# A change to a kernel

A Trainium2 kernel in Tile for eight cores. Each change is traced through the code before it is run; then its result is given, and at the end why.

## The reference

~~~python
import numpy as np
import jax
import jax.numpy as jnp
def _softmax(x, axis=-1):
    return jax.nn.softmax(x, axis=axis)
def _gelu(x):
    return jax.nn.gelu(x, approximate=True)
def _silu(x):
    return jax.nn.silu(x)
def _sigmoid(x):
    return jax.nn.sigmoid(x)
def _layernorm(x, axis=-1, eps=1e-05):
    m = jnp.mean(x, axis=axis, keepdims=True)
    v = jnp.var(x, axis=axis, keepdims=True)
    return (x - m) / jnp.sqrt(v + eps)
def _scatter_add(tgt, idx, src, axis=0):
    return tgt.at[idx].add(src)
def _segment_sum(src, seg, n):
    return jax.ops.segment_sum(src, seg, n)
kernel_name = 'mk_seq_postln_d1_jaxref_r8_2de4f1'
def setup_float32(seed: int=0):
    np.random.seed(seed)
    _w = jnp.asarray
    def _L0_attn_setup():
        import jax, jax.numpy as jnp
        import numpy as np
        B, S, D = (8, 512, 128)
        H, DK, DV, L = (8, 64, 64, 32)
        key = jax.random.key(0)
        ks = jax.random.split(key, 6)
        x = jax.random.normal(ks[0], (B, S, D), dtype=jnp.float32)
        sd = 1.0 / np.sqrt(D)
        Wq = jax.random.normal(ks[1], (D, H * DK), dtype=jnp.float32) * sd
        Wk = jax.random.normal(ks[2], (D, H * DK), dtype=jnp.float32) * sd
        Wv = jax.random.normal(ks[3], (D, H * DV), dtype=jnp.float32) * sd
        betas = jax.random.normal(ks[4], (1, H, 1, DV), dtype=jnp.float32)
        Wo = jax.random.normal(ks[5], (H * DV, D), dtype=jnp.float32) * (1.0 / np.sqrt(H * DV))
        return {'x': x, 'Wq': Wq, 'Wk': Wk, 'Wv': Wv, 'betas': betas, 'Wo': Wo}
    _L0_attn_in = _L0_attn_setup()
    def _L0_ffn_setup():
        import jax, jax.numpy as jnp
        import numpy as np
        B, S, H, F, E = (4, 256, 128, 512, 8)
        key = jax.random.key(0)
        ks = jax.random.split(key, 8)
        s = 1.0 / np.sqrt(H)
        sf = 1.0 / np.sqrt(F)
        return {'x': jax.random.normal(ks[0], (B, S, H), jnp.float32), 'wr': jax.random.uniform(ks[1], (H, E), jnp.float32, -s, s), 'br': jax.random.uniform(ks[2], (E,), jnp.float32, -s, s), 'w1': jax.random.uniform(ks[3], (E, H, F), jnp.float32, -s, s), 'b1': jax.random.uniform(ks[4], (E, F), jnp.float32, -s, s), 'w2': jax.random.uniform(ks[5], (E, F, H), jnp.float32, -sf, sf), 'b2': jax.random.uniform(ks[6], (E, H), jnp.float32, -sf, sf)}
    _L0_ffn_in = _L0_ffn_setup()
    _d = {'L0_attn_x': _L0_attn_in['x'], 'L0_attn_Wq': _L0_attn_in['Wq'], 'L0_attn_Wk': _L0_attn_in['Wk'], 'L0_attn_Wv': _L0_attn_in['Wv'], 'L0_attn_betas': _L0_attn_in['betas'], 'L0_attn_Wo': _L0_attn_in['Wo'], 'L0_ffn_wr': _L0_ffn_in['wr'], 'L0_ffn_br': _L0_ffn_in['br'], 'L0_ffn_w1': _L0_ffn_in['w1'], 'L0_ffn_b1': _L0_ffn_in['b1'], 'L0_ffn_w2': _L0_ffn_in['w2'], 'L0_ffn_b2': _L0_ffn_in['b2']}
    _x0 = _d['L0_attn_x']
    _d['L0_attn_x'] = jax.random.normal(jax.random.fold_in(jax.random.key(0), 1), (1, 2048, 128), dtype=_x0.dtype)
    del _x0
    return _d
def reference_float32(L0_attn_x, L0_attn_Wq, L0_attn_Wk, L0_attn_Wv, L0_attn_betas, L0_attn_Wo, L0_ffn_wr, L0_ffn_br, L0_ffn_w1, L0_ffn_b1, L0_ffn_w2, L0_ffn_b2):
    def _L0_attn_ref(x, Wq, Wk, Wv, betas, Wo):
        import jax, jax.numpy as jnp
        import numpy as np
        B, S, D = (8, 512, 128)
        H, DK, DV, L = (8, 64, 64, 32)
        b, s, d = x.shape
        n_seq = s // L
        xs = x.reshape(b, n_seq, L, d)
        def proj(W, dh):
            p = xs @ W
            return p.reshape(b, n_seq, L, H, dh).transpose(1, 0, 3, 2, 4)
        q = proj(Wq, DK)
        k = proj(Wk, DK)
        v = proj(Wv, DV)
        scale = 1.0 / np.sqrt(DK)
        gate = jax.nn.sigmoid(betas)
        mem0 = jnp.zeros((b, H, DK, DV), dtype=x.dtype)
        z0 = jnp.ones((b, H, DK, 1), dtype=x.dtype) / DK
        def step(carry, inp):
            mem, z = carry
            q_s, k_s, v_s = inp
            sq = jax.nn.elu(q_s) + 1.0
            att_mem = sq @ mem / (sq @ z)
            sk = jax.nn.elu(k_s) + 1.0
            mem = mem + jnp.einsum('bhlk,bhlv->bhkv', sk, v_s)
            z = z + sk.sum(axis=-2, keepdims=True).transpose(0, 1, 3, 2)
            att_dot = jax.nn.softmax(jnp.einsum('bhik,bhjk->bhij', q_s, k_s) * scale, axis=-1)
            att = att_dot @ v_s
            att = gate * att_mem + (1.0 - gate) * att
            return ((mem, z), att)
        _, outs = jax.lax.scan(step, (mem0, z0), (q, k, v))
        out = outs.transpose(1, 0, 3, 2, 4).reshape(b, s, H * DV)
        return out @ Wo
    def _L0_ffn_ref(x, wr, br, w1, b1, w2, b2):
        import jax, jax.numpy as jnp
        import numpy as np
        B, S, H, F, E = (4, 256, 128, 512, 8)
        scores = jnp.einsum('bsh,he->bse', x, wr) + br
        expert_id = jnp.argmax(scores, axis=-1)
        h = jnp.einsum('bsh,ehf->ebsf', x, w1) + b1[:, None, None, :]
        h = jax.nn.gelu(h, approximate=False)
        y = jnp.einsum('ebsf,efh->ebsh', h, w2) + b2[:, None, None, :]
        one_hot = jax.nn.one_hot(expert_id, E, dtype=x.dtype)
        out = jnp.einsum('ebsh,bse->bsh', y, one_hot)
        return out
    x = L0_attn_x
    x = _layernorm(x + _L0_attn_ref(x, L0_attn_Wq, L0_attn_Wk, L0_attn_Wv, L0_attn_betas, L0_attn_Wo), axis=-1)
    x = _layernorm(x + _L0_ffn_ref(x, L0_ffn_wr, L0_ffn_br, L0_ffn_w1, L0_ffn_b1, L0_ffn_w2, L0_ffn_b2), axis=-1)
    return x
_drawn_inputs = setup_float32
def setup_float32(seed=0):
    import zlib
    import numpy as np
    out = dict(_drawn_inputs(seed))
    spreads = {}
    factors = {'L0_ffn_b1': 3.144}
    for name, (base, spread) in spreads.items():
        noise = np.random.default_rng([zlib.crc32(name.encode()), seed]).standard_normal(out[name].shape)
        drawn = base * np.exp(spread * noise) if base else spread * noise
        out[name] = jnp.asarray(drawn.astype(out[name].dtype))
    for name, factor in factors.items():
        out[name] = (out[name] * factor).astype(out[name].dtype)
    return out
def setup_inputs():
    return {k: jnp.asarray(v).astype(jnp.bfloat16) for k, v in setup_float32(0).items()}
def reference(**inputs):
    out = reference_float32(**{k: v.astype(jnp.float32) for k, v in inputs.items()})
    return jax.tree.map(lambda v: v.astype(jnp.bfloat16), out)
~~~

## The kernel

This version passes the check below.

~~~python
import numpy as np
import ml_dtypes
import concourse.bass as bass
from concourse import mybir
BF = mybir.dt.bfloat16
F32 = mybir.dt.float32
U32 = mybir.dt.uint32
AF = mybir.ActivationFunctionType
ALU = mybir.AluOpType
AX = mybir.AxisListType
def input_shard_spec():
    return {"L0_attn_x": (None, ("core_a", "core_b", "hbm"), None)}
CAP = 64
def _consts():
    p = np.arange(128)
    ident = np.eye(128, dtype=np.float32)
    cen = np.concatenate([ident - 1.0 / 128.0, np.zeros((128, 8), np.float32), np.full((128, 4), 1.0 / 128.0, np.float32)], axis=1)
    p4 = 4.0 ** np.arange(8)
    slots = (128.0 + np.arange(64))[None, :] * p4[:, None]
    slots[:, CAP:] = -1.0
    stab = np.broadcast_to(slots.reshape(1, 512), (128, 512))
    small = np.broadcast_to(np.concatenate([np.arange(8.0), p4, np.full(16, 128.0)])[None, :], (128, 32))
    lower = np.where(p[:, None] < p[None, :], 1.0, 0.0)
    blk = np.where(np.arange(8)[:, None] == np.arange(512)[None, :] // 64, 1.0, 0.0)
    z0 = np.zeros((128, 4, 65), np.float32)
    z0[:, :, 64] = 1.0 / 64.0
    win = np.zeros((128, 15, 128), np.float32)
    win[:, 8:] = ident[:, None, :]
    bf = ml_dtypes.bfloat16
    misc = np.concatenate([cen, z0.reshape(128, 260), small, lower], axis=1)
    return misc.astype(bf), stab.astype(bf), blk.astype(bf), win.reshape(128, 1920).astype(bf)
def kernel(tc, ins, outs):
    nc = tc.nc
    x, out = ins["L0_attn_x"], outs[0]
    c_misc, c_k, c_blk, c_win = _consts()
    d_misc = nc.inline_tensor(c_misc, name="cst_misc")
    d_k = nc.inline_tensor(c_k, name="cst_k")
    d_blk = nc.inline_tensor(c_blk, name="cst_blk")
    d_win = nc.inline_tensor(c_win, name="cst_win")
    PE = nc.tensor
    V = nc.vector
    S = nc.scalar
    G = nc.gpsimd
    SY = nc.sync
    with tc.sbuf_pool(name="sb", bufs=1) as sb, tc.psum_pool(name="ps", bufs=1) as ps, tc.manual_schedule():
        PS = ps.tile([128, 4096], F32, offset=0, name="PS")
        def R(b, c0, n):
            return PS[:, b * 512 + c0:b * 512 + c0 + n]
        def RB(b, c0, n):
            return R(b, c0, n // 2).bitcast(BF)
        def R2(b, c0, n):
            return PS[:, b * 512:b * 512 + 1024].rearrange("p (r f) -> p r f", r=2)[:, :, c0:c0 + n]
        def T(shape, name, dt=BF):
            return sb.tile(shape, dt, name=name)
        def T2(shape, name, dt=BF):
            return [sb.tile(shape, dt, name=f"{name}{t}") for t in range(2)]
        xt = T([128, 2, 128], "xt")
        wq = T([128, 512], "wq")
        wk = T([128, 512], "wk")
        wv = T([128, 512], "wv")
        wo = T([128, 4, 128], "wo")
        bet = T([128, 4], "bet")
        wr = T([128, 8], "wr")
        brb = T([128, 8], "brb")
        w1 = T([128, 8, 512], "w1")
        w2 = T([128, 8, 512], "w2")
        b1p = T([128, 512], "b1p")
        b2p = T([128, 128], "b2p")
        idt = T([128, 128], "idt")
        misc = T([128, 560], "misc")
        stab = T([128, 512], "stab")
        blk = T([128, 512], "blk")
        dg = T([128, 8, 128], "dg")
        ident = idt[:]
        cen = misc[:, 0:128]
        cmat = misc[:, 0:136]
        z0 = misc[:, 140:400]
        iota = misc[:, 400:408]
        p4 = misc[:, 408:416]
        base = misc[:, 416:424]
        lower = misc[:, 432:560]
        SY.dma_start(out=xt[:], in_=x[0].rearrange("(t p) f -> p t f", p=128))
        S.dma_start(out=wk[:], in_=ins["L0_attn_Wk"][:, :])
        S.dma_start(out=wv[:], in_=ins["L0_attn_Wv"][:, :])
        SY.dma_start(out=wq[:], in_=ins["L0_attn_Wq"][:, :])
        SY.dma_start(out=bet[:], in_=ins["L0_attn_betas"][0, :, 0, :].rearrange("(c r) d -> (r d) c", r=2))
        SY.dma_start(out=wo[:], in_=ins["L0_attn_Wo"][:, :].rearrange("(c p) f -> p c f", p=128))
        SY.dma_start(out=wr[:], in_=ins["L0_ffn_wr"][:, :])
        SY.dma_start(out=misc[:], in_=d_misc[:, :])
        S.preload_act_table_set("natural_log_exp_and_others")
        inv = T([128, 128], "inv")
        zer = T([128, 260], "zer")
        vg = T2([128, 8, 65], "vg")
        V.memset(inv[:], 1.0 / 128.0)
        ones = T([128, 128], "ones")
        V.memset(ones[:], 1.0)
        V.memset(zer[:], 0.0)
        for t in range(2):
            V.memset(vg[t][:, :, 64:65], 1.0)
        G.memset(idt[:], 0.0)
        G.affine_select(out=idt[:], in_=idt[:], pattern=[[-1, 128]], compare_op=ALU.not_equal, fill=1.0, base=0, channel_multiplier=1)
        pid = G.partition_id()
        G.dma_start(out=dg[:].rearrange("p a b -> p (a b)"), in_=d_win[:, bass.ds(pid * 128, 1024)])
        G.memset(b1p[:], 0.0)
        G.memset(b2p[:], 0.0)
        G.memset(blk[:], 0.0)
        SY.dma_start(out=stab[:], in_=d_k[:, :])
        SY.dma_start(out=blk[0:8, :], in_=d_blk[:, :])
        SY.dma_start(out=brb[:], in_=ins["L0_ffn_br"][:].partition_broadcast(128))
        SY.dma_start(out=b1p[0:8, :], in_=ins["L0_ffn_b1"][:, :])
        SY.dma_start(out=b2p[0:8, :], in_=ins["L0_ffn_b2"][:, :])
        w1d = ins["L0_ffn_w1"][:, :, :].rearrange("e d f -> d e f")
        w2d = ins["L0_ffn_w2"][:, :, :].rearrange("e (p c) h -> p e (c h)", c=4)
        ones4 = ones[:].unsqueeze(1).to_broadcast([128, 4, 128])
        def fill(b, n):
            for _ in range(n):
                PE.matmul(R(b, 0, 512).rearrange("p (a f) -> p a f", a=4), inv[:], ones4, start=True, stop=True)
        def warm(b, c0, k):
            for _ in range(k):
                PE.matmul(R(b, c0, 252).rearrange("p (a f) -> p a f", a=2), inv[:], ones[:, 0:126].unsqueeze(1).to_broadcast([128, 2, 126]), start=False, stop=False, skip_group_check=True)
        def addone(b):
            PE.matmul(R(b, 0, 512).rearrange("p (a f) -> p a f", a=4), inv[:], ones4, start=True, stop=False, skip_group_check=True)
        TK = [slice(0, 128), slice(128, 256)]
        def f4(ap):
            return ap.rearrange("p (a f) -> p a f", a=4)
        fill(7, 2)
        addone(2)
        addone(3)
        for t in range(2):
            PE.transpose(RB(0, 64 * t, 128), xt[:, t, :], ident)
        xT = T([128, 256], "xT")
        V.tensor_copy(xT[:], RB(0, 0, 256))
        sk = T2([128, 512], "sk")
        ek = T2([128, 512], "ek")
        for t in range(2):
            PE.matmul(R(2 + t, 0, 512), xT[:, TK[t]], wk[:], start=False, stop=True, skip_group_check=True)
        for t in range(2):
            PE.matmul(R(4 + t, 0, 512), xT[:, TK[t]], wv[:], start=True, stop=True)
        def v3(t):
            return R(4 + t, 0, 512).rearrange("p (h d) -> p h d", h=8)
        for t in range(2):
            S.activation(ek[t][:], R(2 + t, 0, 512), AF.Exp, bias=-1.0)
            V.scalar_tensor_tensor(sk[t][:], ek[t][:], 1.0, R(2 + t, 0, 512), ALU.min, ALU.max)
        for t in range(2):
            S.activation(vg[t][:, :, 0:64], v3(t), AF.Copy)
        kT = T2([128, 4, 128], "kT")
        qT = T2([128, 4, 128], "qT")
        eq = T2([128, 4, 128], "eq")
        sqT = T2([128, 4, 128], "sqT")
        def proj_k(t):
            for pr in range(4):
                PE.matmul(R(1, pr * 128, 128), wk[:, pr * 128:pr * 128 + 128], xT[:, TK[t]], start=True, stop=True)
        def proj_q(t):
            addone(t)
            for pr in range(4):
                PE.matmul(R(t, pr * 128, 128), wq[:, pr * 128:pr * 128 + 128], xT[:, TK[t]], start=False, stop=(pr == 3), skip_group_check=True)
        def copy_k(t):
            if t == 0:
                V.tensor_copy(kT[t][:], f4(R(1, 0, 512)))
            else:
                S.activation(kT[t][:], f4(R(1, 0, 512)), AF.Copy)
        def copy_q(t):
            S.activation(qT[t][:], f4(R(t, 0, 512)), AF.Copy, bias=-1.0)
        def exp_q(t):
            S.activation(eq[t][:], f4(R(t, 0, 512)), AF.Exp, bias=-1.0)
        def sq(t):
            V.scalar_tensor_tensor(sqT[t][:], eq[t][:], 1.0, f4(R(t, 0, 512)), ALU.min, ALU.max)
        proj_k(0)
        proj_q(0)
        copy_k(0)
        copy_q(0)
        exp_q(0)
        gt2 = T([128, 2, 4], "gt2", F32)
        gate = gt2[:, 0]
        gat1 = gt2[:, 1]
        clo = T([128, 8], "clo")
        woT = T([128, 4, 128], "woT")
        wof = T([128, 4, 128], "wof", F32)
        wsm = T([128, 4, 9], "wsm", F32)
        woat = T([128, 2, 4, 136], "woat")
        wolt = T([128, 2, 4, 8], "wolt")
        grt = T([128, 2, 4, 8], "grt", F32)
        woa = [woat[:, 0], woat[:, 1]]
        wol = [wolt[:, 0], wolt[:, 1]]
        def gates():
            S.activation(gate, bet[:], AF.Exp, scale=-1.0)
        def gates2(i):
            if i == 0:
                V.tensor_scalar(gate, gate, 1.0, None, ALU.add)
            elif i == 1:
                V.reciprocal(gate, gate)
            else:
                V.tensor_scalar(gat1, gate, -1.0, 1.0, ALU.mult, ALU.add)
        def wo_tr():
            for c in range(4):
                PE.transpose(RB(7, 64 * c, 128), wo[:, c, :], ident)
        def wr_mm():
            PE.matmul(R(6, 260, 8), cen, wr[:], start=True, stop=True)
        def wr_hi():
            V.tensor_copy(misc[:, 128:136], R(6, 260, 8))
        def wr_lo():
            V.tensor_tensor(clo[:], R(6, 260, 8), misc[:, 128:136], ALU.subtract)
        def wo_copy():
            S.activation(woT[:], RB(7, 0, 512).rearrange("p (a f) -> p a f", a=4), AF.Copy)
        def wo_mul():
            for c in range(4):
                o = R(6, 272 + c * 16, 9)
                PE.matmul(o, woT[:, c, :], misc[:, 128:137], start=True, stop=False, skip_group_check=True)
                PE.matmul(o[:, 0:8], woT[:, c, :], clo[:], start=False, stop=True, skip_group_check=True)
        def wo_f():
            S.activation(wsm[:], R(6, 272, 64).rearrange("p (a f) -> p a f", a=4)[:, :, 0:9], AF.Copy)
        def wo_gate():
            G.tensor_tensor(wof[:], wo[:], wsm[:, :, 8:9].to_broadcast([128, 4, 128]), ALU.subtract)
            G.tensor_tensor(woa[1][:, :, 0:128], wof[:], gat1.unsqueeze(2).to_broadcast([128, 4, 128]), ALU.mult)
            for k in range(2):
                G.tensor_tensor(grt[:, k], wsm[:, :, 0:8], gt2[:, k].unsqueeze(2).to_broadcast([128, 4, 8]), ALU.mult)
            G.tensor_copy(woat[:, :, :, 128:136], grt[:])
            G.tensor_tensor(wolt[:], grt[:], woat[:, :, :, 128:136], ALU.subtract)
            G.tensor_tensor(woa[0][:, :, 0:128], wof[:], gate.unsqueeze(2).to_broadcast([128, 4, 128]), ALU.mult)
        def hs(h):
            return slice(64 * (h % 2), 64 * (h % 2) + 64)
        def tot():
            for h in range(8):
                f = 65 * (h // 2)
                for t in range(2):
                    PE.matmul(R(6, f, 65)[hs(h), :], sk[t][:, h * 64:h * 64 + 64], vg[t][:, h, :], start=(t == 0), stop=(t == 1))
        def tot0():
            for h in range(8):
                PE.matmul(R(7, 65 * (h // 2), 65)[hs(h), :], sk[0][:, h * 64:h * 64 + 64], vg[0][:, h, :], start=True, stop=True)
        tb = T2([128, 130], "tb")
        t0b = T([128, 4, 65], "t0b")
        every = T2([128, 8, 130], "every")
        fin = T2([128, 128], "fin")
        allo = T2([64, 8, 2, 128], "allo")
        def scores(t):
            for pr in range(4):
                for s in range(4):
                    for par in range(2):
                        r = slice(64 * par, 64 * par + 64)
                        q0 = slice(32 * s, 32 * s + 32)
                        PE.matmul(R(4 + par, 128 * t + 32 * pr, 32)[q0, :], qT[t][r, pr, q0], kT[t][r, pr, q0], start=True, stop=True)
        stb = T2([128, 4, 3, 65], "stb")
        sbk = ((2, 3), (0, 1))
        def states(t, half):
            for s in (3, 2, 1):
                for h in range(4 * half, 4 * half + 4):
                    pr = h // 2
                    PE.matmul(R(sbk[t][pr // 2], 195 * (pr % 2) + 65 * (s - 1), 65)[hs(h), :], sk[t][0:32 * s, h * 64:h * 64 + 64], vg[t][0:32 * s, h, :], start=True, stop=True)
        def copy_states(t, half, e):
            o = stb[t][:, 2 * half:2 * half + 2].rearrange("p a s f -> p (a s f)")
            i = R(sbk[t][half], 0, 390)
            if e == "A":
                S.activation(o, i, AF.Copy)
            else:
                V.tensor_copy(o, i)
        mx = T2([128, 2, 4], "mx", F32)
        sd = T2([128, 2, 4, 32], "sd", F32)
        P = T2([128, 2, 4, 32], "P")
        Pn = T2([128, 2, 4, 32], "Pn")
        PT = T2([128, 2, 4, 32], "PT")
        sm = T2([128, 2, 4], "sm", F32)
        def sm_max(t):
            v = R2(4, 128 * t, 128).rearrange("p r (a k) -> p r a k", a=4)
            V.tensor_reduce(mx[t][:], v, AX.X, ALU.max)
        def sm_sub(t):
            v = R2(4, 128 * t, 128).rearrange("p r (a k) -> p r a k", a=4)
            V.tensor_tensor(sd[t][:], v, mx[t][:].unsqueeze(3).to_broadcast([128, 2, 4, 32]), ALU.subtract)
        def sm_exp(t):
            S.activation(P[t][:], sd[t][:], AF.Exp, scale=0.125)
        def sm_sum(t):
            V.tensor_reduce(sm[t][:], P[t][:], AX.X, ALU.add)
        def sm_rec(t):
            V.reciprocal(sm[t][:], sm[t][:])
        def sm_mul(t, e):
            e.tensor_tensor(Pn[t][:], P[t][:], sm[t][:].unsqueeze(3).to_broadcast([128, 2, 4, 32]), ALU.mult)
        def sm_tr(t):
            V.transpose(PT[t][:].rearrange("p r a k -> p (r a k)"), Pn[t][:].rearrange("p r a k -> p (r a k)"))
        asT = T2([128, 4, 4, 32], "asT")
        abk = ((2, 3, 4, 5), (2, 3, 4, 5))
        def seg_att(t):
            for h in range(8):
                for s in range(4):
                    r = slice(32 * s, 32 * s + 32)
                    PE.matmul(R(abk[t][s], 32 * (h // 2), 32)[hs(h), :], vg[t][r, h, 0:64], PT[t][r, h % 2, h // 2, :], start=True, stop=True)
        def copy_as(t, s0, n, e):
            b = abk[t][s0]
            i = PS[:, b * 512:(b + n) * 512].rearrange("p (s f) -> p s f", s=n)[:, :, 0:128]
            o, i = asT[t][:, :, s0:s0 + n].rearrange("p c s q -> p s c q"), i.rearrange("p s (c q) -> p s c q", c=4)
            if e == "A":
                S.activation(o, i, AF.Copy)
            else:
                V.tensor_copy(o, i)
        nbk = ((2, 3), (6, 7))
        def nv(t, par, c0=0, n=260):
            return R(nbk[t][par], c0, n)
        def nv2(t):
            b0, b1 = nbk[t]
            v = PS[:].rearrange("p (b f) -> p b f", b=8)[:, b0:b1 + 1:b1 - b0, 0:260]
            return v.rearrange("p r (a k) -> p r a k", a=4)
        def mem_first(t):
            for par in range(2):
                r = slice(64 * par, 64 * par + 64)
                if t == 0:
                    PE.matmul(nv(t, par)[0:32, :], sqT[t][r, 0, 0:32], zer[r, :], start=True, stop=False, skip_group_check=True)
                else:
                    for pr in range(4):
                        PE.matmul(nv(t, par, 65 * pr, 65), sqT[t][r, pr, :], t0b[r, pr, :], start=(pr == 0), stop=False, skip_group_check=True)
        def mem_local(t, i):
            for pr in (2 * i, 2 * i + 1):
                for s in (1, 2, 3):
                    for par in range(2):
                        r = slice(64 * par, 64 * par + 64)
                        q0 = slice(32 * s, 32 * s + 32)
                        PE.matmul(nv(t, par, 65 * pr, 65)[q0, :], sqT[t][r, pr, q0], stb[t][r, pr, s - 1, :], start=(t == 0 and pr == 0), stop=False, skip_group_check=True)
        mp = T2([128, 2, 65], "mp")
        mbk = (6, 7)
        def copy_mp(i):
            o, p = mp[i][:].rearrange("p a f -> p (a f)"), R(mbk[i], 260 * i, 130)
            if i == 0:
                V.tensor_tensor(o, p, z0[:, 0:130], ALU.add)
            else:
                S.activation(o, p, AF.Copy)
        def prior(i):
            o = R(mbk[i], 260 * i, 130)
            for r8 in range(8):
                PE.matmul(o, dg[:, 7 - r8, :], every[i][:, r8, :], start=(r8 == 0), stop=(i == 0 and r8 == 7))
            if i == 1:
                PE.matmul(o, ident, z0[:, 0:130], start=False, stop=True)
        def mem_prior(t, i):
            for pr in (2 * i, 2 * i + 1):
                for par in range(2):
                    r = slice(64 * par, 64 * par + 64)
                    PE.matmul(nv(t, par, 65 * pr, 65), sqT[t][r, pr, :], mp[i][r, pr % 2, :], start=False, stop=(pr == 3), skip_group_check=True)
        att = T2([128, 4, 2, 64], "att")
        rm = T2([128, 2, 4], "rm", F32)
        am = T2([128, 4, 128], "am")
        jk = T2([128, 128], "jk")
        var = T2([128, 1], "var", F32)
        rstd = T2([128, 1], "rstd", F32)
        lg = T2([128, 8], "lg", F32)
        x1 = T2([128, 128], "x1")
        m8 = T2([128, 8], "m8", F32)
        i8 = T2([128, 8], "i8", U32)
        D = T2([128, 512], "D")
        DT = T2([128, 4, 128], "DT")
        oh = T2([128, 8], "oh")
        ow = T2([128, 8], "ow")
        junk = T2([128, 8], "junk", F32)
        slot = T2([128, 1], "slot", F32)
        xm = T([128, 8, 64], "xm")
        def att_rec(t):
            v = nv2(t)
            V.reciprocal(rm[t][:], v[:, :, :, 64])
        def att_mul(t):
            v = nv2(t)
            V.tensor_tensor(att[t][:].rearrange("p a r d -> p r a d"), v[:, :, :, 0:64], rm[t][:].unsqueeze(3).to_broadcast([128, 2, 4, 64]), ALU.mult)
        def rp(t):
            return R(1 if t == 0 else 6, 0, 136)
        def proj_x(t):
            r = rp(t)
            PE.matmul(r, xT[:, TK[t]], cmat, start=True, stop=False, skip_group_check=True)
            PE.matmul(r[:, 128:136], xT[:, TK[t]], clo[:], start=False, stop=False, skip_group_check=True)
        def proj_w(t, k, last):
            for c in range(4):
                a = asT[t][:, c].rearrange("p s q -> p (s q)") if k == 1 else am[t][:, c, :]
                PE.matmul(rp(t), a, woa[k][:, c, :], start=False, stop=False, skip_group_check=True)
                PE.matmul(rp(t)[:, 128:136], a, wol[k][:, c, :], start=False, stop=(last and c == 3), skip_group_check=True)
        def abank(t, c):
            return (0, 64 * c) if t == 0 else ((0, 7)[c // 2], 64 * (c % 2))
        def att_tr(t):
            for c in range(4):
                PE.transpose(RB(*abank(t, c), 128), att[t][:, c].rearrange("p b d -> p (b d)"), ident)
        def copy_am(t, i, n, e):
            o, p = am[t][:, i:i + n], RB(*abank(t, i), 128 * n).rearrange("p (a f) -> p a f", a=n)
            if e == "A":
                S.activation(o, p, AF.Copy)
            else:
                V.tensor_copy(o, p)
        def n1_sq(t):
            S.activation(jk[t][:], rp(t)[:, 0:128], AF.Square, scale=float(128 ** -0.5), accum_out=var[t][:])
        def n1_rs(t):
            S.activation(var[t][:], var[t][:], AF.Ln, bias=1e-5)
            S.activation(rstd[t][:], var[t][:], AF.Exp, scale=-0.5)
        def n1_x(t):
            S.activation(x1[t][:], rp(t)[:, 0:128], AF.Copy, scale=rstd[t][:])
        def rd_lg(t):
            V.scalar_tensor_tensor(lg[t][:], rp(t)[:, 128:136], rstd[t][:, 0:1], brb[:], ALU.mult, ALU.add)
        def rd_max(t):
            V.max(m8[t][:], lg[t][:])
        def rd_idx(t):
            V.max_index(i8[t][:], m8[t][:], lg[t][:])
        def rd_oh(t):
            V.tensor_tensor(oh[t][:], iota, i8[t][:, 0:1].to_broadcast([128, 8]), ALU.is_equal)
        def rd_ow(t):
            V.tensor_tensor(ow[t][:], oh[t][:], p4, ALU.mult)
        def rank(t):
            o = R(7, 256 + 8 * t, 8)
            PE.matmul(o, ident, base, start=True, stop=False, skip_group_check=True)
            if t == 1:
                PE.matmul(o, ones[:], oh[0][:], start=False, stop=False, skip_group_check=True)
            PE.matmul(o, lower, oh[t][:], start=False, stop=True, skip_group_check=True)
        def rd_slot(t):
            V.scalar_tensor_tensor(junk[t][:], ow[t][:], 1.0, R(7, 256 + 8 * t, 8), ALU.mult, ALU.mult, accum_out=slot[t][:])
        def rd_D(t, sl, c0=0, n=512):
            V.tensor_scalar(D[t][:, c0:c0 + n], stab[:, c0:c0 + n], sl[t][:, 0:1], None, ALU.is_equal)
        def count():
            for t in range(2):
                PE.matmul(R(7, 272, 8), ones[:], oh[t][:], start=(t == 0), stop=(t == 1), skip_group_check=True)
        flag = T([1, 1], "flag", mybir.dt.int32)
        def overflow():
            V.tensor_reduce(flag[:], R(7, 272, 8)[0:1, :], AX.X, ALU.max)
        def load_flag():
            return nc.values_load(flag[:], engines=(mybir.EngineType.PE, mybir.EngineType.DVE, mybir.EngineType.Activation), min_val=0, max_val=256)
        def route(t):
            for i in range(2):
                PE.matmul(R(4 + i, 0, 256), x1[t][:], D[t][:, 256 * i:256 * i + 256], start=(t == 0), stop=(t == 1), skip_group_check=True)
        def copy_xm(i, e):
            o, p = xm[:, 4 * i:4 * i + 4, :].rearrange("p a f -> p (a f)"), R(4 + i, 0, 256)
            if e == "A":
                S.activation(o, p, AF.Copy)
            else:
                V.tensor_copy(o, p)
        def d_tr(t):
            for c in range(4):
                PE.transpose(RB(6, 256 * t + 64 * c, 128), D[t][:, 128 * c:128 * c + 128], ident)
        def copy_DT(t):
            V.tensor_copy(DT[t][:], f4(RB(6, 256 * t, 512)))
        w1v = w1[:].rearrange("p e (f c) -> p e c f", c=4)
        b1v = b1p[:].rearrange("p (f c) -> p c f", c=4)
        w2v = w2[:].rearrange("p e (c h) -> p e c h", c=4)
        g = T([128, 4, 512], "g")
        hbk = (2, 3, 1, 0)
        def up_b(fc):
            PE.matmul(R(hbk[fc], 0, 512), b1v[:, fc, :], blk[:], start=True, stop=False, skip_group_check=True)
        def up(fc):
            for e in range(8):
                PE.matmul(R(hbk[fc], 64 * e, 64), w1v[:, e, fc, :], xm[:, e, :], start=False, stop=(e == 7), skip_group_check=True)
        def gelu(fc):
            S.activation(g[:, fc, :], R(hbk[fc], 0, 512), AF.Gelu)
        def yv(pr):
            return R(4 + pr // 2, 128 * (pr % 2), 128)
        def down_b():
            for pr in range(4):
                PE.matmul(yv(pr), blk[:, 128 * pr:128 * pr + 128], b2p[:], start=(pr % 2 == 0), stop=False, skip_group_check=True)
        def down(fc):
            for e in range(8):
                PE.matmul(yv(e // 2)[hs(e), :], g[:, fc, 64 * e:64 * e + 64], w2v[:, e, fc, :], start=False, stop=(fc == 3), skip_group_check=True)
        ym = T([128, 4, 128], "ym")
        def copy_y(i, e):
            o, p = ym[:, 2 * i:2 * i + 2, :].rearrange("p a f -> p (a f)"), R(4 + i, 0, 256)
            if e == "A":
                S.activation(o, p, AF.Copy)
            else:
                V.tensor_copy(o, p)
        def rs(t):
            return R(7 if t == 0 else hbk[0], 0, 128)
        def res(t):
            PE.matmul(rs(t), ident, x1[t][:], start=True, stop=False, skip_group_check=True)
        def unsort(t, i):
            for c in (2 * i, 2 * i + 1):
                PE.matmul(rs(t), DT[t][:, c, :], ym[:, c, :], start=False, stop=(c == 3), skip_group_check=True)
        pw = T2([128, 1], "pw", F32)
        slk = T2([128, 1], "slk", F32)
        okk = T2([128, 1], "okk", F32)
        xmk = T([128, 8, 64], "xmk")
        Dk = T2([128, 512], "Dk")
        DTk = T2([128, 4, 128], "DTk")
        gk = T([128, 512], "gk")
        ymk = T([128, 4, 128], "ymk")
        def extra(k):
            for t in range(2):
                V.scalar_tensor_tensor(junk[t][:], oh[t][:], 1.0, p4, ALU.mult, ALU.mult, accum_out=pw[t][:])
                V.scalar_tensor_tensor(slk[t][:], pw[t][:], float(-CAP * k), slot[t][:], ALU.mult, ALU.add)
                V.scalar_tensor_tensor(okk[t][:], pw[t][:], 128.0, slk[t][:], ALU.mult, ALU.is_le)
                V.tensor_tensor(slk[t][:], slk[t][:], okk[t][:], ALU.mult)
                V.tensor_scalar(Dk[t][:], stab[:], slk[t][:, 0:1], None, ALU.is_equal)
                PE.matmul(R(3, 0, 512), x1[t][:], Dk[t][:], start=(t == 0), stop=(t == 1), skip_group_check=True)
                for c in range(4):
                    PE.transpose(RB(6, 256 * t + 64 * c, 128), Dk[t][:, 128 * c:128 * c + 128], ident)
            S.activation(xmk[:].rearrange("p a f -> p (a f)"), R(3, 0, 512), AF.Copy)
            for t in range(2):
                V.tensor_copy(DTk[t][:], f4(RB(6, 256 * t, 512)))
            for pr in range(4):
                PE.matmul(R(3, 128 * pr, 128), blk[:, 128 * pr:128 * pr + 128], b2p[:], start=(pr == 0), stop=False, skip_group_check=True)
            for fc in range(4):
                b = fc % 2
                PE.matmul(R(b, 0, 512), b1v[:, fc, :], blk[:], start=True, stop=False, skip_group_check=True)
                for e in range(8):
                    PE.matmul(R(b, 64 * e, 64), w1v[:, e, fc, :], xmk[:, e, :], start=False, stop=(e == 7), skip_group_check=True)
                S.activation(gk[:], R(b, 0, 512), AF.Gelu)
                for e in range(8):
                    PE.matmul(R(3, 128 * (e // 2), 128)[hs(e), :], gk[:, 64 * e:64 * e + 64], w2v[:, e, fc, :], start=False, stop=(fc == 3), skip_group_check=True)
            V.tensor_copy(ymk[:].rearrange("p a f -> p (a f)"), R(3, 0, 512))
            for t in range(2):
                for c in range(4):
                    PE.matmul(rs(t), DTk[t][:, c, :], ymk[:, c, :], start=False, stop=False, skip_group_check=True)
        st6 = T2([128, 6], "st6", F32)
        mv = T2([128, 2], "mv", F32)
        lv = T2([128, 1], "lv", F32)
        r2 = T2([128, 1], "r2", F32)
        def n2_bn(t):
            V.bn_stats(st6[t][:], rs(t))
        def n2_ag(t):
            V.bn_aggr(mv[t][:], st6[t][:])
        def extras(flagv, k=1):
            if k < 256 // CAP:
                with tc.If(flagv > CAP * k, preferred_fallthrough_block=False):
                    S.preload_act_table_set("gelu_and_others")
                    extra(k)
                    extras(flagv, k + 1)
                    if k == 1:
                        n2_bn(0)
                    S.preload_act_table_set("natural_log_exp_and_others")
        def n2_ln(t):
            S.activation(lv[t][:], mv[t][:, 1:2], AF.Ln, bias=1e-5)
        def n2_ex(t):
            S.activation(r2[t][:], lv[t][:], AF.Exp, scale=-0.5)
        def n2_out(t):
            V.tensor_scalar(fin[t][:], rs(t), mv[t][:, 0:1], r2[t][:, 0:1], ALU.subtract, ALU.mult)
        with tc.collective(replica_groups=[list(range(8))], shared_outs=[every[0][:], every[1][:], allo[0][:], allo[1][:]], sems=4) as cc:
            def gather(t):
                inc = cc.remote_dma_broadcast_einops(allo[t][:], fin[t][:], remote_sem=cc.sems[2 + t], repeat="R (p u) f -> S p R u f", sizes={"u": 2})
                cc.wait_inc(cc.sems[2 + t], inc, acquire=[allo[t][:]])
            def store(t):
                SY.dma_start(out=out[0].rearrange("(r t p u) f -> p t r (u f)", r=8, t=2, p=64)[:, t], in_=allo[t][:].rearrange("p r u f -> p r (u f)"))
            wo_tr()
            gates()
            tot()
            for i in range(2):
                tbi = V.tensor_copy(tb[i][:], R(6, 130 * i, 130))
                inc = cc.remote_dma_broadcast_einops(every[i][:], tb[i][:], remote_sem=cc.sems[i], repeat="R p f -> S p R f")
                cc.wait_inc(cc.sems[i], inc, acquire=[every[i][:]])
            for di in (SY.dma_start(out=w1[:, 0:4], in_=w1d[:, 0:4]),
                       SY.dma_start(out=w1[:, 4:8], in_=w1d[:, 4:8]),
                       SY.dma_start(out=w2[:, 0:4], in_=w2d[:, 0:4]),
                       SY.dma_start(out=w2[:, 4:8], in_=w2d[:, 4:8])):
                tc.add_manual_dep(di.ins, tbi.ins.name, mybir.DependencyInfo(mybir.DependencyClass.Sync, mybir.DependencyReason.DATA), reason="after exchange")
            proj_k(1)
            scores(0)
            sm_max(0)
            wr_mm()
            states(0, 0)
            wr_hi()
            states(0, 1)
            wo_copy()
            sm_sub(0)
            tot0()
            copy_k(1)
            wr_lo()
            gates2(0)
            sm_exp(0)
            sq(0)
            wo_mul()
            copy_states(0, 0, "A")
            proj_q(1)
            wo_f()
            copy_states(0, 1, "A")
            gates2(1)
            sm_sum(0)
            gates2(2)
            wo_gate()
            sm_rec(0)
            prior(0)
            S.activation(t0b[:], f4(R(7, 0, 260)), AF.Copy)
            exp_q(1)
            prior(1)
            copy_q(1)
            sm_mul(0, V)
            copy_mp(0)
            mem_first(0)
            mem_local(0, 0)
            mem_local(0, 1)
            mem_prior(0, 0)
            copy_mp(1)
            sm_tr(0)
            mem_prior(0, 1)
            scores(1)
            sq(1)
            sm_max(1)
            states(1, 0)
            copy_states(1, 0, "A")
            states(1, 1)
            att_rec(0)
            sm_sub(1)
            sm_exp(1)
            copy_states(1, 1, "A")
            att_mul(0)
            sm_sum(1)
            sm_rec(1)
            sm_mul(1, V)
            mem_first(1)
            mem_local(1, 0)
            warm(5, 260, 1)
            seg_att(0)
            copy_as(0, 0, 4, "A")
            mem_local(1, 1)
            mem_prior(1, 0)
            mem_prior(1, 1)
            att_tr(0)
            copy_am(0, 0, 4, "A")
            att_rec(1)
            sm_tr(1)
            att_mul(1)
            proj_x(0)
            proj_w(0, 1, False)
            seg_att(1)
            proj_w(0, 0, True)
            copy_as(1, 0, 2, "A")
            copy_as(1, 2, 2, "V")
            n1_sq(0)
            proj_x(1)
            att_tr(1)
            copy_am(1, 2, 2, "V")
            copy_am(1, 0, 2, "A")
            proj_w(1, 1, False)
            warm(5, 260, 1)
            n1_rs(0)
            rd_lg(0)
            rd_max(0)
            proj_w(1, 0, True)
            rd_idx(0)
            rd_oh(0)
            n1_sq(1)
            n1_rs(1)
            n1_x(0)
            up_b(0)
            up_b(1)
            rank(0)
            up_b(3)
            up_b(2)
            rd_ow(0)
            rd_lg(1)
            rd_slot(0)
            n1_x(1)
            S.preload_act_table_set("gelu_and_others")
            rd_max(1)
            rd_idx(1)
            rd_oh(1)
            rank(1)
            rd_ow(1)
            rd_D(0, slot, 0, 256)
            rd_slot(1)
            rd_D(0, slot, 256, 256)
            route(0)
            rd_D(1, slot)
            route(1)
            copy_xm(0, "A")
            copy_xm(1, "V")
            count()
            d_tr(0)
            d_tr(1)
            res(0)
            overflow()
            up(0)
            gelu(0)
            down_b()
            for fc in range(1, 4):
                up(fc)
                gelu(fc)
            copy_DT(0)
            copy_DT(1)
            flagv = load_flag()
            res(1)
            for fc in range(4):
                down(fc)
            copy_y(0, "A")
            S.preload_act_table_set("natural_log_exp_and_others")
            copy_y(1, "V")
            unsort(0, 0)
            unsort(0, 1)
            unsort(1, 0)
            unsort(1, 1)
            n2_bn(0)
            extras(flagv)
            n2_bn(1)
            n2_ag(0)
            n2_ag(1)
            n2_ln(0)
            n2_ln(1)
            n2_ex(0)
            n2_ex(1)
            n2_out(0)
            gather(0)
            n2_out(1)
            gather(1)
            store(0)
            store(1)
~~~

## The check

Each version is built for the chip and then run in the instruction-level simulator with its race detector on. The run must end, and the outputs must be finite and agree with the reference within bounds. A version can fail by a data race, a semaphore race, a deadlock, NaN or inf, wrong values, a read of memory that it has not written, or a refusal by the build. The simulator fills memory that was never written with NaN and refuses most reads of bytes that still belong to an earlier tile. Tile gives a tile its slot at its first write; tiles of one tag take their slots in the order in which the code first writes them, while other ready work may be reordered; a deadlock over slots is found when the kernel is built.

## Change 1, to the kernel above

~~~diff
--- before.py
+++ after.py
@@ -92,6 +92,8 @@
         zer = T([128, 260], "zer")
         vg = T2([128, 8, 65], "vg")
         V.memset(inv[:], 1.0 / 128.0)
+        onef = T([128, 4], "onef", F32)
+        G.memset(onef[:], -1.0)
         ones = T([128, 128], "ones")
         V.memset(ones[:], 1.0)
         V.memset(zer[:], 0.0)
@@ -184,13 +186,10 @@
         wol = [wolt[:, 0], wolt[:, 1]]
         def gates():
             S.activation(gate, bet[:], AF.Exp, scale=-1.0)
-        def gates2(i):
-            if i == 0:
-                V.tensor_scalar(gate, gate, 1.0, None, ALU.add)
-            elif i == 1:
-                V.reciprocal(gate, gate)
-            else:
-                V.tensor_scalar(gat1, gate, -1.0, 1.0, ALU.mult, ALU.add)
+        def gates2():
+            G.tensor_scalar(gate, gate, 1.0, None, ALU.add)
+            G.tensor_tensor(gate, gate, onef[:], ALU.pow)
+            G.tensor_scalar(gat1, gate, -1.0, 1.0, ALU.mult, ALU.add)
         def wo_tr():
             for c in range(4):
                 PE.transpose(RB(7, 64 * c, 128), wo[:, c, :], ident)
@@ -226,7 +225,7 @@
                     PE.matmul(R(6, f, 65)[hs(h), :], sk[t][:, h * 64:h * 64 + 64], vg[t][:, h, :], start=(t == 0), stop=(t == 1))
         def tot0():
             for h in range(8):
-                PE.matmul(R(7, 65 * (h // 2), 65)[hs(h), :], sk[0][:, h * 64:h * 64 + 64], vg[0][:, h, :], start=True, stop=True)
+                PE.matmul(R(7, 130 + 65 * (h // 2), 65)[hs(h), :], sk[0][:, h * 64:h * 64 + 64], vg[0][:, h, :], start=True, stop=True)
         tb = T2([128, 130], "tb")
         t0b = T([128, 4, 65], "t0b")
         every = T2([128, 8, 130], "every")
@@ -276,7 +275,7 @@
         def sm_tr(t):
             V.transpose(PT[t][:].rearrange("p r a k -> p (r a k)"), Pn[t][:].rearrange("p r a k -> p (r a k)"))
         asT = T2([128, 4, 4, 32], "asT")
-        abk = ((2, 3, 4, 5), (2, 3, 4, 5))
+        abk = ((4, 5, 0, 1), (4, 5, 0, 1))
         def seg_att(t):
             for h in range(8):
                 for s in range(4):
@@ -313,15 +312,15 @@
                         q0 = slice(32 * s, 32 * s + 32)
                         PE.matmul(nv(t, par, 65 * pr, 65)[q0, :], sqT[t][r, pr, q0], stb[t][r, pr, s - 1, :], start=(t == 0 and pr == 0), stop=False, skip_group_check=True)
         mp = T2([128, 2, 65], "mp")
-        mbk = (6, 7)
+        mbk = (7, 6)
         def copy_mp(i):
-            o, p = mp[i][:].rearrange("p a f -> p (a f)"), R(mbk[i], 260 * i, 130)
+            o, p = mp[i][:].rearrange("p a f -> p (a f)"), R(mbk[i], 0, 130)
             if i == 0:
                 V.tensor_tensor(o, p, z0[:, 0:130], ALU.add)
             else:
                 S.activation(o, p, AF.Copy)
         def prior(i):
-            o = R(mbk[i], 260 * i, 130)
+            o = R(mbk[i], 0, 130)
             for r8 in range(8):
                 PE.matmul(o, dg[:, 7 - r8, :], every[i][:, r8, :], start=(r8 == 0), stop=(i == 0 and r8 == 7))
             if i == 1:
@@ -355,7 +354,7 @@
             v = nv2(t)
             V.tensor_tensor(att[t][:].rearrange("p a r d -> p r a d"), v[:, :, :, 0:64], rm[t][:].unsqueeze(3).to_broadcast([128, 2, 4, 64]), ALU.mult)
         def rp(t):
-            return R(1 if t == 0 else 6, 0, 136)
+            return R(3 if t == 0 else 6, 0, 136)
         def proj_x(t):
             r = rp(t)
             PE.matmul(r, xT[:, TK[t]], cmat, start=True, stop=False, skip_group_check=True)
@@ -366,7 +365,7 @@
                 PE.matmul(rp(t), a, woa[k][:, c, :], start=False, stop=False, skip_group_check=True)
                 PE.matmul(rp(t)[:, 128:136], a, wol[k][:, c, :], start=False, stop=(last and c == 3), skip_group_check=True)
         def abank(t, c):
-            return (0, 64 * c) if t == 0 else ((0, 7)[c // 2], 64 * (c % 2))
+            return (2, 64 * c) if t == 0 else ((2, 7)[c // 2], 64 * (c % 2))
         def att_tr(t):
             for c in range(4):
                 PE.transpose(RB(*abank(t, c), 128), att[t][:, c].rearrange("p b d -> p (b d)"), ident)
@@ -429,7 +428,7 @@
         b1v = b1p[:].rearrange("p (f c) -> p c f", c=4)
         w2v = w2[:].rearrange("p e (c h) -> p e c h", c=4)
         g = T([128, 4, 512], "g")
-        hbk = (2, 3, 1, 0)
+        hbk = (2, 1, 0, 3)
         def up_b(fc):
             PE.matmul(R(hbk[fc], 0, 512), b1v[:, fc, :], blk[:], start=True, stop=False, skip_group_check=True)
         def up(fc):
@@ -535,89 +534,89 @@
                        SY.dma_start(out=w2[:, 0:4], in_=w2d[:, 0:4]),
                        SY.dma_start(out=w2[:, 4:8], in_=w2d[:, 4:8])):
                 tc.add_manual_dep(di.ins, tbi.ins.name, mybir.DependencyInfo(mybir.DependencyClass.Sync, mybir.DependencyReason.DATA), reason="after exchange")
+            gates2()
             proj_k(1)
             scores(0)
+            copy_k(1)
+            wo_copy()
             sm_max(0)
             wr_mm()
             states(0, 0)
             wr_hi()
-            states(0, 1)
-            wo_copy()
             sm_sub(0)
-            tot0()
-            copy_k(1)
+            proj_q(1)
             wr_lo()
-            gates2(0)
             sm_exp(0)
             sq(0)
+            copy_q(1)
+            prior(0)
+            sm_sum(0)
             wo_mul()
             copy_states(0, 0, "A")
-            proj_q(1)
             wo_f()
+            scores(1)
+            exp_q(1)
+            copy_mp(0)
+            sm_rec(0)
+            sm_mul(0, G)
+            wo_gate()
+            states(0, 1)
             copy_states(0, 1, "A")
-            gates2(1)
-            sm_sum(0)
-            gates2(2)
-            wo_gate()
-            sm_rec(0)
-            prior(0)
-            S.activation(t0b[:], f4(R(7, 0, 260)), AF.Copy)
-            exp_q(1)
+            sm_max(1)
             prior(1)
-            copy_q(1)
-            sm_mul(0, V)
-            copy_mp(0)
+            sm_sub(1)
+            sm_exp(1)
+            copy_mp(1)
+            tot0()
             mem_first(0)
             mem_local(0, 0)
             mem_local(0, 1)
             mem_prior(0, 0)
-            copy_mp(1)
+            mem_prior(0, 1)
+            sq(1)
+            S.activation(t0b[:], f4(R(7, 130, 260)), AF.Copy)
+            states(1, 0)
+            sm_sum(1)
+            copy_states(1, 0, "A")
             sm_tr(0)
-            mem_prior(0, 1)
-            scores(1)
-            sq(1)
-            sm_max(1)
-            states(1, 0)
-            copy_states(1, 0, "A")
             states(1, 1)
+            sm_rec(1)
             att_rec(0)
-            sm_sub(1)
-            sm_exp(1)
+            sm_mul(1, V)
             copy_states(1, 1, "A")
-            att_mul(0)
-            sm_sum(1)
-            sm_rec(1)
-            sm_mul(1, V)
+            sm_tr(1)
             mem_first(1)
             mem_local(1, 0)
-            warm(5, 260, 1)
-            seg_att(0)
-            copy_as(0, 0, 4, "A")
+            att_mul(0)
+            warm(5, 260, 2)
             mem_local(1, 1)
             mem_prior(1, 0)
             mem_prior(1, 1)
+            seg_att(0)
+            copy_as(0, 2, 2, "A")
+            copy_as(0, 0, 2, "A")
+            att_rec(1)
+            att_mul(1)
             att_tr(0)
+            proj_x(0)
             copy_am(0, 0, 4, "A")
-            att_rec(1)
-            sm_tr(1)
-            att_mul(1)
-            proj_x(0)
+            warm(5, 260, 3)
+            seg_att(1)
+            att_tr(1)
             proj_w(0, 1, False)
-            seg_att(1)
-            proj_w(0, 0, True)
             copy_as(1, 0, 2, "A")
             copy_as(1, 2, 2, "V")
+            copy_am(1, 0, 2, "A")
+            copy_am(1, 2, 2, "V")
+            proj_x(1)
+            proj_w(1, 1, False)
+            proj_w(0, 0, True)
             n1_sq(0)
-            proj_x(1)
-            att_tr(1)
-            copy_am(1, 2, 2, "V")
-            copy_am(1, 0, 2, "A")
-            proj_w(1, 1, False)
+            proj_w(1, 0, True)
             warm(5, 260, 1)
             n1_rs(0)
             rd_lg(0)
             rd_max(0)
-            proj_w(1, 0, True)
             rd_idx(0)
             rd_oh(0)
             n1_sq(1)
~~~

### Trace

1. Hunks in order.
   - `onef` is a new [128,4] F32 tile, set to -1.0 by GpSimd.
   - `gates2` becomes one function with three GpSimd instructions on `gt2`.
   - `tot0` moves to bank 7 columns 130..390.
   - `abk` changes from banks 2,3,4,5 to 4,5,0,1.
   - `mbk` becomes (7,6), and both priors now start at column 0.
   - `rp(0)` moves from bank 1 to bank 3.
   - `abank` moves from bank 0 to bank 2.
   - `hbk` becomes (2,1,0,3).
   - The call list from `gates2()` to `n1_sq(1)` is reordered. `sm_mul(0, G)` goes to GpSimd and the `warm` counts change.

2. Gates. `gates()` writes `gate = exp(-bet)` on ScalarE before the exchange. GpSimd then adds 1, raises to `onef` = -1 and forms `gat1 = 1 - gate`. That equals the old reciprocal. `onef[:]` is [128,4] F32, the shape of `gate`, and is written near the top. All operands are in SBUF, as GpSimd needs. The Trainium skill does not say whether GpSimd's two-tensor form takes a power operation; nothing printed refuses it. Each Q7 core reads only the partitions it wrote, and the tracked dependencies cover the chain. The reader `wo_gate` comes later, after `wo_f`.

3. Bank 7, early. `wo_tr` fills fp32 columns 0..256, and `wo_copy` reads them before `prior(0)` now writes `R(7, 0, 130)`. The prior has 8 matmuls: r8=0 starts and r8=7 stops. `copy_mp(0)` reads the same `R(mbk[0], 0, 130)` and adds `z0`. Next is `tot0`, for h=0 at column 130, h=4 at 260, h=7 at 325..390, each with start and stop. Could those starts damage the prior? They clear bits, not data, and `copy_mp(0)` precedes them. The reader is `f4(R(7, 130, 260))`, which agrees with 130..390.

4. Bank 6, early. `tot` writes 0..260, and the two `tb` copies read it. `wr_mm` writes 260..268, read by `wr_hi` and `wr_lo`. `wo_mul` writes 272..329, read by `wo_f`. Only then does `prior(1)` start at 0..130, adding `ident` times `z0` as its ninth matmul, and `copy_mp(1)` reads it. `wo_mul`'s start for c=1 clears the bits of c=0, but c=0's second matmul has already been issued and added. No group is open across another start.

5. Banks 0 and 1, first half. `proj_k(1)` reuses bank 1 after `copy_k(0)`. `copy_k(1)` precedes `proj_q(1)`, whose `addone(1)` starts the whole bank. `copy_q(1)`, `exp_q(1)` and `sq(1)` all read bank 1 before `states(1, 1)` overwrites it. For bank 0, `sq(0)` is listed well before `states(1, 0)`. `eq[1]` exists before `sq(1)`, and `qT[1]` and `kT[1]` exist before `scores(1)`.

6. Scores. `scores(1)` moved ahead, into banks 4 and 5 columns 128..256. Do its starts harm the columns 0..128 of `scores(0)`? `sm_sub(0)` has already read those, and data would survive anyway. The chain `sm_max(1)`, `sm_sub(1)`, `sm_exp(1)`, `sm_sum(1)`, `sm_rec(1)`, `sm_mul(1, V)`, `sm_tr(1)` is in order. For t=0, `sm_rec(0)` on VectorE precedes `sm_mul(0, G)`, which touches SBUF only, and `sm_tr(0)` follows.

7. Memory attention t=0, banks 2 and 3. `copy_states(0, 0)` and `copy_states(0, 1)` both precede `mem_first(0)`. That zero matmul starts quadrant 0 over 260 columns. `mem_local(0, 0)` starts quadrants 1..3 at pr=0, and pr=1..3 find clear bits and overwrite. Both locals precede `mem_prior(0, 0)`, so every bit is set and all four priors add. `mp[1]` is written before `mem_prior(0, 1)`.

8. Memory attention t=1, banks 6 and 7. `mem_first(1)` starts each bank at pr=0 and needs `t0b`, whose copy is listed earlier; bank 6's last reader is `copy_mp(1)`. The locals and priors all use start=False onto set bits. `stb[1]` halves 0 and 1 are copied before the local that reads each one.

9. `seg_att(0)`: s=0 to bank 4, s=1 to 5, s=2 to 0, s=3 to 1. Can different row tiles meet in a bank? The PSUM page of the Trainium skill says row tiles may not write one bank at once. Row group 32·s goes to its own bank for each s, so they do not. Banks 0 and 1 last held `states(1, ·)`, read by both copies; banks 4 and 5 last held scores, read by `sm_sub(1)`. `copy_as(0, 2, 2, "A")` takes b=`abk[0][2]`=0, so adjacent banks 0 and 1; s0=0 gives 4 and 5. A four-bank slice from 4 would be wrong, but no call has n=4 now. `seg_att(1)` follows both copies, and its own copies split 2+2 likewise.

10. `warm(5, 260, …)` writes columns 260..512 of bank 5, disjoint from every live column. Its same-bank pairing with ScalarE's `copy_as` is ordered by bank tracking. It has start=False, so it clears nothing.

11. Bank 2: `att_tr(0)` writes after `att_mul(0)`. `copy_am(0, 0, 4, "A")` reads fp32 columns 0..256. `att_tr(1)` then writes c=0,1 to bank 2 and c=2,3 to bank 7, the latter after `att_mul(1)`. The two `copy_am(1, …)` calls address the matching places.

12. Bank 3: `proj_x(0)` starts after `att_mul(0)`. `proj_w(0, 1, False)` and `proj_w(0, 0, True)` add, with `asT[0]` and `am[0]` ready. Readers are `n1_sq(0)`, `rd_lg(0)` and `n1_x(0)`. Does the new `hbk` overwrite it? `up_b(3)` goes to bank 3 and is listed after `n1_x(0)`. `up_b(0)`, `up_b(1)` and `up_b(2)` go to 2, 1 and 0, already read by the `copy_am` and `copy_as` calls.

13. Tail. `rs(1)` is still bank `hbk[0]`=2, started by `res(1)` after `gelu(0)`. `extra` uses 3, 6, 0 and 1, all free after the four gelus, and adds into 7 and 2.

14. Hang check. Each core's send depends on `tot` and `tb` alone. Moving `prior(0)` earlier on PE delays only later work and nothing a peer waits for. Every read in the new order follows its writer, so no printed cycle exists.

15. No fault was found. The riskiest new access is `rp(0)` in bank 3, closed by `n1_x(0)` being listed before `up_b(3)`. The remaining doubt is the power operation on GpSimd, which would be a build refusal. The forecast is a pass.

Verdict before the run: it passes the check (chance of passing: 84 in 100).

### Result

The version passed the check.

## Why change 1 passed

A near version gave wrong values:

~~~text
AssertionError: relative error 1.388241e-01 > 2e-2
assert 0.13882410620226363 < 0.02
~~~

From that version to this one:

~~~diff
--- before.py
+++ after.py
@@ -536,8 +536,8 @@
                 tc.add_manual_dep(di.ins, tbi.ins.name, mybir.DependencyInfo(mybir.DependencyClass.Sync, mybir.DependencyReason.DATA), reason="after exchange")
             gates2()
+            proj_k(1)
+            scores(0)
             copy_k(1)
             wo_copy()
-            proj_k(1)
-            scores(0)
             sm_max(0)
             wr_mm()
@@ -561,28 +561,28 @@
             sm_mul(0, G)
             wo_gate()
+            states(0, 1)
+            copy_states(0, 1, "A")
+            sm_max(1)
             prior(1)
-            sm_max(1)
-            states(0, 1)
+            sm_sub(1)
+            sm_exp(1)
             copy_mp(1)
-            sm_sub(1)
+            tot0()
             mem_first(0)
             mem_local(0, 0)
+            mem_local(0, 1)
             mem_prior(0, 0)
-            sm_exp(1)
-            copy_states(0, 1, "A")
-            tot0()
+            mem_prior(0, 1)
             sq(1)
             S.activation(t0b[:], f4(R(7, 130, 260)), AF.Copy)
             states(1, 0)
             sm_sum(1)
-            mem_local(0, 1)
-            mem_prior(0, 1)
             copy_states(1, 0, "A")
             sm_tr(0)
             states(1, 1)
             sm_rec(1)
+            att_rec(0)
             sm_mul(1, V)
             copy_states(1, 1, "A")
-            att_rec(0)
             sm_tr(1)
             mem_first(1)
@@ -601,16 +601,18 @@
             proj_x(0)
             copy_am(0, 0, 4, "A")
-            proj_w(0, 1, False)
+            warm(5, 260, 3)
             seg_att(1)
             att_tr(1)
-            proj_w(0, 0, True)
+            proj_w(0, 1, False)
             copy_as(1, 0, 2, "A")
             copy_as(1, 2, 2, "V")
             copy_am(1, 0, 2, "A")
             copy_am(1, 2, 2, "V")
-            n1_sq(0)
             proj_x(1)
             proj_w(1, 1, False)
+            proj_w(0, 0, True)
+            n1_sq(0)
             proj_w(1, 0, True)
+            warm(5, 260, 1)
             n1_rs(0)
             rd_lg(0)
~~~

The order is easiest to break where a PSUM bank changes meaning between two calls.

In bank 1, `proj_k(1)` writes `R(1, pr * 128, 128)` and only then does `copy_k(1)` read it into `kT[1]`. In the near version `copy_k(1)` stands before `proj_k(1)`. The bank then still holds `proj_k(0)`, so `kT[1]` gets tile 0's keys, and the new keys are overwritten by `proj_q(1)` unread.

In bank 3, `states(0, 1)` writes columns 0 to 390, and here `copy_states(0, 1, "A")` empties them before `mem_first(0)`. In the near version that copy follows `mem_first(0)`, `mem_local(0, 0)` and `mem_prior(0, 0)`. These have overwritten columns 0 to 130 on all partitions, and columns 130 to 260 on partitions 0 to 31, so `stb[0]` takes wrong sums for pairs 2 and 3.

Dependencies follow the order of the calls, so each misplaced read is synchronised, finite and stale or overwritten. That fits a bare "relative error 1.388241e-01" with no race or NaN. The message names no line, and each fault's share of the error was not run.

On a chip. No chip run of this version is shown, and a pass in the simulator leaves that open.

The trace in hindsight. The forecast was right. Step 7 decided it for bank 3: both state copies precede `mem_first(0)`. Step 5 covered bank 1 only in part: it puts `copy_k(1)` before `proj_q(1)` but never says that it follows `proj_k(1)`; step 14 covers that only with "Every read in the new order follows its writer".

One step is false. Step 14: "Each core's send depends on `tot` and `tb` alone". That holds for the two `every` sends; the two `gather` sends take `fin[t]`, which depends on both received `every` buffers, so `prior(0)` does feed what peers receive. No cycle follows, since the `tb` sends need no received data. Step 13 is loose on bank 6: its last readers before `extra` are `copy_DT(0)` and `copy_DT(1)`, listed after the four gelus and still before `extras(flagv)`.

The pass settles step 2's doubt: the build accepts `ALU.pow` in GpSimd's two-tensor form, and its values hold.

To carry over. When calls that share a PSUM bank are reordered, list for each bank every writer and reader in call order, and check that each copy follows its own producer and precedes the next writer of the same columns and partitions. Call-order dependencies make a misplaced copy orderly but wrong.
